# PE filler transposes added to the attention, spare-pair, last-block and first-expert steps, with ACT, DVE and PE work reordered in the late blocks

A Trainium2 kernel in raw Bass, reviewed for correctness before it was run.

## The reference

~~~python
import numpy as np
import jax
import jax.numpy as jnp
def _softmax(x, axis=-1):
    return jax.nn.softmax(x, axis=axis)
def _gelu(x):
    return jax.nn.gelu(x, approximate=True)
def _silu(x):
    return jax.nn.silu(x)
def _sigmoid(x):
    return jax.nn.sigmoid(x)
def _layernorm(x, axis=-1, eps=1e-05):
    m = jnp.mean(x, axis=axis, keepdims=True)
    v = jnp.var(x, axis=axis, keepdims=True)
    return (x - m) / jnp.sqrt(v + eps)
def _scatter_add(tgt, idx, src, axis=0):
    return tgt.at[idx].add(src)
def _segment_sum(src, seg, n):
    return jax.ops.segment_sum(src, seg, n)
kernel_name = 'mk_seq_postln_d1_jaxref_r8_310f0e'
def setup_inputs(seed: int=0):
    np.random.seed(seed)
    _w = jnp.asarray
    def _L0_attn_setup():
        import jax, jax.numpy as jnp
        import numpy as np
        EMBED_DIM = 128
        NUM_HEADS = 16
        HEAD_DIM = EMBED_DIM // NUM_HEADS
        BATCH = 2
        SEQ = 256
        BASE = 10000.0
        EPS = 1e-05
        def _lrpe(t, theta, offset=0):
            n = t.shape[-2]
            idx = (jnp.arange(n) + offset).reshape(1, -1, 1).astype(theta.dtype)
            ang = theta * idx
            return jnp.concatenate([t * jnp.cos(ang), t * jnp.sin(ang)], axis=-1)
        key = jax.random.key(seed)
        ks = jax.random.split(key, 8)
        d, h, hd = (EMBED_DIM, NUM_HEADS, HEAD_DIM)
        s = d ** (-0.5)
        x = jax.random.normal(ks[0], (BATCH, SEQ, d), dtype=jnp.float32)
        Wq = jax.random.normal(ks[1], (d, d), dtype=jnp.float32) * s
        Wk = jax.random.normal(ks[2], (d, d), dtype=jnp.float32) * s
        Wv = jax.random.normal(ks[3], (d, d), dtype=jnp.float32) * s
        Wo = jax.random.normal(ks[4], (d, d), dtype=jnp.float32) * s
        G1 = jax.random.normal(ks[5], (d, hd), dtype=jnp.float32) * s
        G2 = jax.random.normal(ks[6], (hd, d), dtype=jnp.float32) * hd ** (-0.5)
        gamma = jnp.ones((d,), jnp.float32)
        beta = jnp.zeros((d,), jnp.float32)
        theta = jnp.asarray((BASE ** (-2.0 / (h * hd) * np.arange(h * hd))).reshape(h, 1, hd), dtype=jnp.float32)
        return {'x': x, 'Wq': Wq, 'Wk': Wk, 'Wv': Wv, 'Wo': Wo, 'G1': G1, 'G2': G2, 'gamma': gamma, 'beta': beta, 'theta': theta}
    _L0_attn_in = _L0_attn_setup()
    def _L0_ffn_setup():
        import jax, jax.numpy as jnp
        import numpy as np
        B, S, H = (4, 256, 128)
        E, K = (8, 2)
        I_R, I_S = (4 * H, 8 * H)
        CAP_FACTOR = 1.25
        SCALE = 1.0
        key = jax.random.key(seed)
        ks = jax.random.split(key, 9)
        std = 0.02
        return {'x': jax.random.normal(ks[0], (B, S, H), jnp.float32), 'router_w': std * jax.random.normal(ks[1], (E, H), jnp.float32), 'rg': std * jax.random.normal(ks[2], (E, H, I_R), jnp.float32), 'ru': std * jax.random.normal(ks[3], (E, H, I_R), jnp.float32), 'rd': std * jax.random.normal(ks[4], (E, I_R, H), jnp.float32), 'sg': std * jax.random.normal(ks[5], (H, I_S), jnp.float32), 'su': std * jax.random.normal(ks[6], (H, I_S), jnp.float32), 'sd': std * jax.random.normal(ks[7], (I_S, H), jnp.float32)}
    _L0_ffn_in = _L0_ffn_setup()
    _d = {'L0_attn_x': _L0_attn_in['x'], 'L0_attn_Wq': _L0_attn_in['Wq'], 'L0_attn_Wk': _L0_attn_in['Wk'], 'L0_attn_Wv': _L0_attn_in['Wv'], 'L0_attn_Wo': _L0_attn_in['Wo'], 'L0_attn_G1': _L0_attn_in['G1'], 'L0_attn_G2': _L0_attn_in['G2'], 'L0_attn_gamma': _L0_attn_in['gamma'], 'L0_attn_beta': _L0_attn_in['beta'], 'L0_attn_theta': _L0_attn_in['theta'], 'L0_ffn_router_w': _L0_ffn_in['router_w'], 'L0_ffn_rg': _L0_ffn_in['rg'], 'L0_ffn_ru': _L0_ffn_in['ru'], 'L0_ffn_rd': _L0_ffn_in['rd'], 'L0_ffn_sg': _L0_ffn_in['sg'], 'L0_ffn_su': _L0_ffn_in['su'], 'L0_ffn_sd': _L0_ffn_in['sd']}
    _x0 = _d['L0_attn_x']
    _d['L0_attn_x'] = jax.random.normal(jax.random.fold_in(jax.random.key(seed), 1), (16, 512, 128), dtype=_x0.dtype)
    del _x0
    return _d
def reference(L0_attn_x, L0_attn_Wq, L0_attn_Wk, L0_attn_Wv, L0_attn_Wo, L0_attn_G1, L0_attn_G2, L0_attn_gamma, L0_attn_beta, L0_attn_theta, L0_ffn_router_w, L0_ffn_rg, L0_ffn_ru, L0_ffn_rd, L0_ffn_sg, L0_ffn_su, L0_ffn_sd):
    def _L0_attn_ref(x, Wq, Wk, Wv, Wo, G1, G2, gamma, beta, theta):
        import jax, jax.numpy as jnp
        import numpy as np
        EMBED_DIM = 128
        NUM_HEADS = 16
        HEAD_DIM = EMBED_DIM // NUM_HEADS
        BATCH = 2
        SEQ = 256
        BASE = 10000.0
        EPS = 1e-05
        def _lrpe(t, theta, offset=0):
            n = t.shape[-2]
            idx = (jnp.arange(n) + offset).reshape(1, -1, 1).astype(theta.dtype)
            ang = theta * idx
            return jnp.concatenate([t * jnp.cos(ang), t * jnp.sin(ang)], axis=-1)
        b, n, d = x.shape
        h, hd = (NUM_HEADS, HEAD_DIM)
        q = jax.nn.silu(x @ Wq)
        k = jax.nn.silu(x @ Wk)
        v = x @ Wv
        split = lambda t: t.reshape(b, n, h, hd).transpose(0, 2, 1, 3)
        q, k, v = (split(q), split(k), split(v))
        q = _lrpe(q, theta)
        k = _lrpe(k, theta)
        mask = jnp.tril(jnp.ones((n, n), dtype=x.dtype))
        energy = jnp.einsum('bhnd,bhmd->bhnm', q, k) * mask
        out = jnp.einsum('bhnm,bhmd->bhnd', energy, v)
        out = out.transpose(0, 2, 1, 3).reshape(b, n, d)
        out = out @ Wo
        gate = jax.nn.sigmoid(x @ G1 @ G2)
        out = out * gate
        mu = jnp.mean(out, axis=-1, keepdims=True)
        var = jnp.var(out, axis=-1, keepdims=True)
        out = (out - mu) / jnp.sqrt(var + EPS) * gamma + beta
        return out
    def _L0_ffn_ref(x, router_w, rg, ru, rd, sg, su, sd):
        import jax, jax.numpy as jnp
        import numpy as np
        B, S, H = (4, 256, 128)
        E, K = (8, 2)
        I_R, I_S = (4 * H, 8 * H)
        CAP_FACTOR = 1.25
        SCALE = 1.0
        b, s, h = x.shape
        T = b * s
        capacity = max(int(CAP_FACTOR * T / E), 1)
        xf = x.reshape(T, h)
        eps = jnp.finfo(x.dtype).eps
        xn = xf * jax.lax.rsqrt(jnp.mean(xf * xf, axis=-1, keepdims=True) + eps)
        logits = xn @ router_w.T
        probs = jax.nn.softmax(logits, axis=-1)
        topk_p, topk_i = jax.lax.top_k(probs, K)
        rw = topk_p / jnp.sum(topk_p, axis=-1, keepdims=True)
        one_hot = jax.nn.one_hot(topk_i, E, dtype=x.dtype)
        mask = one_hot.sum(1)
        wdense = (one_hot * rw[..., None]).sum(1)
        sel = mask.T.astype(bool)
        order = jnp.argsort(~sel, axis=1, stable=True)
        dispatch = order[:, :capacity]
        count = sel.sum(axis=1)
        valid = (jnp.arange(capacity)[None, :] < count[:, None]).astype(x.dtype)
        xg = xf[dispatch]
        gate = jax.nn.silu(jnp.einsum('ech,ehi->eci', xg, rg))
        up = jnp.einsum('ech,ehi->eci', xg, ru)
        eout = jnp.einsum('eci,eih->ech', gate * up, rd)
        w = jnp.take_along_axis(wdense.T, dispatch, axis=1)
        contrib = eout * (w * valid)[..., None]
        routed = jnp.zeros_like(xf).at[dispatch.reshape(-1)].add(contrib.reshape(-1, h))
        shared = jax.nn.silu(x @ sg) * (x @ su) @ sd
        return shared + SCALE * routed.reshape(b, s, h)
    x = L0_attn_x
    x = _layernorm(x + _L0_attn_ref(x, L0_attn_Wq, L0_attn_Wk, L0_attn_Wv, L0_attn_Wo, L0_attn_G1, L0_attn_G2, L0_attn_gamma, L0_attn_beta, L0_attn_theta), axis=-1)
    x = _layernorm(x + _L0_ffn_ref(x, L0_ffn_router_w, L0_ffn_rg, L0_ffn_ru, L0_ffn_rd, L0_ffn_sg, L0_ffn_su, L0_ffn_sd), axis=-1)
    return x
_drawn_inputs = setup_inputs
def setup_inputs(seed=0):
    import zlib
    import numpy as np
    out = dict(_drawn_inputs(seed))
    spreads = {'L0_attn_gamma': (1.0, 0.2), 'L0_attn_beta': (0.0, 0.1)}
    factors = {'L0_ffn_router_w': 8.0,
     'L0_ffn_rg': 8.0,
     'L0_ffn_ru': 8.0,
     'L0_ffn_rd': 8.0,
     'L0_ffn_sg': 3.431,
     'L0_ffn_su': 3.402,
     'L0_ffn_sd': 3.403}
    for name, (base, spread) in spreads.items():
        noise = np.random.default_rng([zlib.crc32(name.encode()), seed]).standard_normal(out[name].shape)
        drawn = base * np.exp(spread * noise) if base else spread * noise
        out[name] = jnp.asarray(drawn.astype(out[name].dtype))
    for name, factor in factors.items():
        out[name] = (out[name] * factor).astype(out[name].dtype)
    return out
~~~

## The kernel before

This version passed the check below.

Parts that the change does not touch are left out, as marked.

~~~python
import concourse.bass as bass
from concourse import mybir
from contextlib import ExitStack
f32 = mybir.dt.float32
f32r = mybir.dt.float32r
bf16 = mybir.dt.bfloat16
i32 = mybir.dt.int32
u32 = mybir.dt.uint32
ALU = mybir.AluOpType
ACT = mybir.ActivationFunctionType
AX = mybir.AxisListType
P = 128
D = 128
B, S = 16, 512
NC = S // P
T = 64
NS = S // T - 1
H, HD = 16, 8
E, FR, FS = 8, 512, 1024
CAP = int(1.25 * B * S / E)
SLOTS = E * CAP
RW = D + 3
NT = B * S
NOWHERE = 4.0 * NT
CT = CAP // P
LATE = 3
NB = 6
DIRECT = 10
EARLY = B - LATE
GROUPS = [(0, 4), (4, 4), (8, 2)]
EPS = 1e-5
EPS_RMS = 2.0 ** -23
FAR = 16384.0
TWO_PI = [6.28125, 0.0019350051879882812, 3.01991598e-07]
MAGIC = 12582912.0
PI_IN = 3.1415925
def build(nc, x, wqk, wvg, g1t, g2, wo, gamma, beta, theta, rwt, rg, ru, rd, sg, su, sd, out):
# ... lines 38 to 40 left out
    with ctx:
        def sb(name, shape, dt=f32):
            return ctx.enter_context(nc.sbuf_tensor(name, shape, dt))
        def sem(name):
            return ctx.enter_context(nc.semaphore(name))
        xg_d = nc.dram_tensor("dispatched_rows", [SLOTS, RW], f32, kind="Internal").ap()
        sum_d = nc.dram_tensor("summed_rows", [NT, D], f32, kind="Internal").ap()
        sum_b = sum_d.rearrange("(b p c) d -> b p (c d)", b=B, p=P)
        x1_d = nc.dram_tensor("x1_rows", [LATE, P, NC * D], f32, kind="Internal").ap()
# ... lines 50 to 65 left out
        COARSE, FINE = S // 32, 32
        PARTS = 2 * (COARSE + FINE)
# ... lines 68 to 82 left out
        QT = sb("QT", [P, 2, 2, 2, 2 * P])
        KT = sb("KT", [P, 2, 2, S])
        q_space = sb("QM", [P, 8 * S])
        QM = q_space[:, 0:4 * S].rearrange("p (g h t c n) -> p g h t c n", g=2, t=2, c=2, h=2)
        Kt = sb("Kt", [P, 2, NC, 256])
        VP = sb("VP", [P, 2, NC, 512])
        EM = sb("EM", [P, 2, 2, 8, T])
        SM = sb("SM", [P, NS, 128])
# ... lines 91 to 134 left out
        SF = 5
# ... lines 136 to 143 left out
        with nc.sbuf_tensor("hidden_rounded", [P, FS // P, S], f32r) as place:
# ... lines 145 to 159 left out
        EB2 = ctx.enter_context(nc.psum_tensor("energy_banks", [P, 2, 512], f32))
        EG2 = ctx.enter_context(nc.psum_tensor("energy_and_gate_banks", [P, 2, 512], f32))
        banks = [ctx.enter_context(nc.psum_tensor(f"bank{i}", [P, 512], f32)) for i in range(4)]
        PB, OB, SBK, GB, UB = banks[0:2], EG2[:, 0], banks[2], EG2[:, 1], banks[3]
        AV2 = EB2[:, :, 4 * T:8 * T]
        EB = [EB2[:, 0], EB2[:, 1], GB, UB]
# ... lines 166 to 217 left out
        def shared_turn(b):
            if 2 <= b < DIRECT + 2:
                return b - 2
            return None
        def spare_turn(b, k):
            return 2 * (b - DIRECT - 2) + k
        def dispatches(n):
# ... lines 225 to 273 left out
        SPARE, RELOADED, AGAIN = DIRECT, DIRECT + 1, DIRECT + 2
        def rows_stored(b):
            return sum(16 if k < DIRECT + 4 else 32 for k in range(DIRECT + 2, b + 1) if k != B)
        EARLY_SUMS = [m for m in range(B) if m not in [late(i) for i in range(LATE)]]
        JOBS = [[(m, False) for m in EARLY_SUMS[0:3]]]
# ... lines 279 to 281 left out
        FIRST_JOB = [sum(len(x) for x in JOBS[:g]) for g in range(LATE + 1)]
        ALL_JOBS = [j for x in JOBS for j in x]
        block = ctx.enter_context(nc.Block())
        @block.sync
        def _(sp):
# ... lines 287 to 392 left out
            sp.wait_ge(e_xT, 3 * E)
            sp.wait_ge(v_xs, EARLY)
            load_x1(1)
            load_x1(2)
# ... lines 397 to 413 left out
        def _(gp):
# ... lines 415 to 420 left out
            for n in (0, P // 4):
                g.affine_select(out=bits[:, n:n + P // 4], in_=bits[:, n:n + P // 4], compare_op=ALU.not_equal, fill=0.25, base=-2 * n,
                                pattern=[[-2, P // 4]], channel_multiplier=1).then_inc(c_pool, 1)
            g.memset(ident[:], 0.0).then_inc(c_id, 1)
            gp.wait_ge(c_id, 1)
            g.affine_select(out=ident[:], in_=ident[:], compare_op=ALU.not_equal, fill=1.0, base=0,
# ... lines 427 to 640 left out
        def _(act):
# ... lines 642 to 651 left out
            def silu(f, par, i):
                if projected_once(f):
                    need(act, pe_qk, 4 * f + 2 * i + 2)
                    need(act, v_qk, 4 * f)
                    need(act, once_ld[i], 64 * (f - 3))
                    a.activation(sq[:, i], PB[i][:], ACT.Silu).then_inc(a_silu, 2)
                    return
                need(act, pe_qk, 4 * f + i + 1)
# ... lines 660 to 662 left out
                if f == 0 and i == 0:
                    act.wait_ge(v_wq, 1)
                a.activation(sq[:, i % 2], PB[i % 2][:], ACT.Silu).then_inc(a_silu, 1)
            def copy_out(b, c, par):
                need(act, pe_av, 4 * b + c + 1)
# ... lines 668 to 670 left out
            def values(f, par, i):
# ... lines 672 to 679 left out
                a.activation(dst, src, ACT.Tanh, scale=0.5).then_inc(a_th, 1)
            def shared_silu(b, f, q=None):
                q = shared_turn(b) if q is None else q
                if q is not None:
# ... lines 684 to 686 left out
                    a.activation(sf[:, n % SF], GB[:], ACT.Silu).then_inc(a_sf, 1)
            def hidden_hi(b, f, q=None):
                q = shared_turn(b) if q is None else q
                if q is not None:
# ... lines 691 to 695 left out
            def copy_down(q):
                need(act, pe_dn, q + 1)
                need(act, pe_dT, q)
                a.activation(down_T(q), UB[:], ACT.Copy).then_inc(a_dT, 1)
            def normed(b):
                need(act, g_c1, normed_before(b + 1))
# ... lines 702 to 711 left out
            def step(b, par):
                f, fp = b + 1, 1 - par
                front, core = within(b, -1, 14), within(b, 0, B - 1)
                def input_hi(n=f):
                    need(act, pe_xT, n + 1)
                    need(act, pe_vg, 2 * n)
                    a.activation(xhi[:, 0], input_bank(n), ACT.Copy).then_inc(a_xhi, 1)
                def rows_turned():
                    need(act, pe_x1T, b - 1)
                    a.activation(x1T[:], PB[1][:], ACT.Copy).then_inc(a_x1T, 1)
                def rows_hi():
                    need(act, a_x1T, b - 1)
# ... lines 724 to 730 left out
                def opening():
# ... lines 732 to 736 left out
                    act.wait_ge(c_g, 1)
                    a.activation(wvg_s[:, D:2 * D], PB[1][:, 0:D], ACT.Copy).then_inc(a_g, 1)
                    act.wait_ge(a_g, 1)
                    a.activation(wvg_hi, wvg_s, ACT.Copy).then_inc(a_wvg, 1)
# ... lines 741 to 771 left out
                def with_feed_forward():
# ... lines 773 to 803 left out
                    copy_out(b, 2, par)
                    shared_silu(b, 5)
                    values(f, fp, 1)
                    hidden_hi(b, 5)
                    keys_by_token()
                    shared_silu(b, 6)
                    shared_silu(b, 7)
                    hidden_hi(b, 6)
                    hidden_hi(b, 7)
                def with_spare_pairs():
                    s0, s1 = spare_turn(b, 0), spare_turn(b, 1)
                    if b == DIRECT + 2:
                        copy_out(b - 1, 3, 1 - par)
                        scaled(b - 1, par)
                        input_hi()
                        copy_down(shared_turn(b - 1))
                    else:
                        input_hi()
                        copy_out(b - 1, 3, 1 - par)
                        shared_silu(b, s0, SPARE)
                    silu(f, fp, 0)
                    if b == DIRECT + 2:
                        rows_turned()
                        rows_hi()
                        copy_out(b, 0, par)
                        silu(f, fp, 1)
                        copy_out(b, 1, par)
                        shared_silu(b, s0, SPARE)
                        silu(f, fp, 2)
                        silu(f, fp, 3)
                        values(f, fp, 0)
                        hidden_hi(b, s0, SPARE)
                        values(f, fp, 1)
                        copy_out(b, 2, par)
                    else:
                        silu(f, fp, 1)
                        copy_out(b, 0, par)
                        hidden_hi(b, s0, SPARE)
                        rows_turned()
                        shared_silu(b, s1, SPARE)
                        copy_out(b, 1, par)
                        hidden_hi(b, s1, SPARE)
                        silu(f, fp, 2)
                        silu(f, fp, 3)
                        values(f, fp, 0)
                        copy_out(b, 2, par)
                        values(f, fp, 1)
                    if b == DIRECT + 2:
                        shared_silu(b, s1, SPARE)
                    keys_by_token()
                    second_choice(b, par)
                    if b == DIRECT + 2:
                        hidden_hi(b, s1, SPARE)
                def last_block():
                    s0, s1 = spare_turn(b, 0), spare_turn(b, 1)
                    shared_silu(b, s0, SPARE)
                    copy_out(b - 1, 3, 1 - par)
                    hidden_hi(b, s0, SPARE)
                    copy_out(b, 0, par)
                    shared_silu(b, s1, SPARE)
                    rows_turned()
                    copy_out(b, 1, par)
                    hidden_hi(b, s1, SPARE)
                    copy_out(b, 2, par)
                    second_choice(b, par)
                if b == -1:
                    opening()
                elif b < 2:
                    first_blocks()
                elif b < DIRECT + 2:
                    with_feed_forward()
                elif b < B - 1:
                    with_spare_pairs()
                else:
# ... lines 878 to 899 left out
            act.wait_ge(pe_x1T, B - 1)
            a.activation(x1T[:], PB[1][:], ACT.Copy).then_inc(a_x1T, 1)
            for f in range(3, 6):
                spread_silu(RELOADED, f)
# ... lines 904 to 906 left out
            act.wait_ge(pe_x1T, B)
            a.activation(x1T[:], PB[1][:], ACT.Copy).then_inc(a_x1T, 1)
            act.wait_ge(pe_again, 2)
            act.wait_ge(pe_up, 8 * AGAIN)
# ... lines 911 to 914 left out
            def split_late(r, n):
                need(act, m_x1T, n)
                a.activation(x1T[:], PB[1][:], ACT.Copy).then_inc(m_a, 1)
                need(act, m_a, n)
                need(act, pe_up, 8 * r)
# ... lines 920 to 950 left out
            def group(g):
                r = EARLY + g
                def normed(n, cs=range(NC)):
                    i = n % NB
                    need(act, m_s, n + 1)
                    for c in cs:
                        a.activation(ac[:, i, c], ac[:, i, c], ACT.Identity, scale=rs3[:, i, c:c + 1],
                                     bias=shift[:, i, c:c + 1]).then_inc(m_o, 1)
                def shared_silu(f):
                    need(act, pe_gt, 8 * r + f + 1)
                    need(act, v_h, 8 * r + f - 1)
# ... lines 962 to 982 left out
        def _(dve):
# ... lines 984 to 1008 left out
            v.tensor_scalar(sines[:], sines[:], PI_IN, -PI_IN, ALU.min, ALU.max).then_inc(v_ang, 1)
            dve.wait_ge(a_xhi, 1)
            v.tensor_tensor(xlo[:, 0], PB[0][:], xhi[:, 0].bitcast(f32), ALU.subtract).then_inc(v_xlo, 1)
            dve.wait_ge(c_sin, 1)
            by_place = table[:].rearrange("p i (a b) -> p i a b", b=FINE)
# ... lines 1014 to 1043 left out
            def mask_state(b, k):
                if within(b, 0, B - 1) and k < NS:
                    need(dve, pe_S, NS * b + k + 1)
                    need(dve, pe_av, 4 * (b - 1) + (k + 1) // 2 + 1)
                    v.tensor_tensor(SM[:, k, 0:64], SBK[:, 0:64], headmask[:].rearrange("p t n -> p (t n)"),
                                    ALU.mult).then_inc(v_S, 1)
            def shared_add(q, rows, bank=UB):
                if q <= SPARE:
                    need(dve, pe_dT, q + 1)
# ... lines 1053 to 1055 left out
                if q == 0:
                    need(dve, g_fill, P)
                v.tensor_tensor(xs[:, q % 2], rows, bank[:].rearrange("p (c d) -> p c d", c=NC), ALU.add).then_inc(v_xs, 1)
            def shared_hidden(b, f, q=None):
                q = shared_turn(b) if q is None else q
                if q is not None:
                    n = 8 * q + f
                    need(dve, a_sf, n + 1)
                    need(dve, pe_up, n + 1)
                    v.tensor_tensor(sf[:, n % SF], sf[:, n % SF], UB[:], ALU.mult).then_inc(v_h, 1)
            def hidden_lo(b, f, q=None):
                q = shared_turn(b) if q is None else q
# ... lines 1068 to 1098 left out
            def centre(b):
# ... lines 1100 to 1103 left out
                for c in range(NC):
                    v.scalar_tensor_tensor(wv[:, c], y2[:, c], mv[:, c, 0:1], gam[:], ALU.subtract,
                                           ALU.mult).then_inc(v_ln, 1)
            def add_input(b):
                need(dve, v_ln, 8 * (b - 1) + 4)
                need(dve, g_xb, b)
                need(dve, g_r1, b)
                need(dve, v_x1, 4 * (b - 1))
                if normed_by_act(b):
                    v.tensor_tensor(s1[:], wv[:], xb[:, (b - 1) % 2], ALU.add).then_inc(v_ln, 4)
                    return
                for c in range(NC):
# ... lines 1116 to 1130 left out
            def copy_logits(b):
                need(dve, pe_lg, b - 1)
                v.tensor_copy(lg[:].rearrange("p c e -> p (c e)"), PB[1][:, 0:8 * NC]).then_inc(v_lg, 1)
            def two_best(b):
                R = 9 * (b - 2)
# ... lines 1136 to 1141 left out
            def choices(b, par):
                R = 9 * (b - 2)
# ... lines 1144 to 1152 left out
            def read_positions(b):
                need(dve, pe_pos, b - 1)
                posb = position_bank(b).rearrange("p (c e) -> p c e", c=NC)
                v.tensor_scalar(over[:], posb, float(CAP), FAR, ALU.is_ge, ALU.mult).then_inc(v_P, 1)
                v.tensor_tensor(slotv[:], posb, eoff[:], ALU.add).then_inc(v_pos, 1)
            def slots(b, par):
                v.tensor_reduce(seen_f[:], mb[:].rearrange("p c e -> p e c"), AX.X, ALU.add).then_inc(v_P, 1)
# ... lines 1160 to 1172 left out
            def step(b, par):
# ... lines 1174 to 1272 left out
                def with_spare_pairs():
                    s0, s1 = spare_turn(b, 0), spare_turn(b, 1)
                    mask_state(b, 0)
                    if b == DIRECT + 2:
# ... lines 1277 to 1285 left out
                        rows_of_block_lo()
                        mask_state(b, 2)
                        shared_add(b - 3, x1[:, 1 - par, :, 0:D])
                        turn(f, fp, 0)
                        gate_norm(b)
                        mask(b, par, 1)
                        mask_state(b, 3)
                        turn(f, fp, 1)
                        copy_logits(b)
                        gate_moments(b)
                        mask_state(b, 4)
                        shared_hidden(b, s0, SPARE)
                        two_best(b)
                        mask(b, par, 2)
                        mask_state(b, 5)
                        turn(f, fp, 2)
                        turn(f, fp, 3)
                        hidden_lo(b, s0, SPARE)
                        choices(b, par)
                        centre(b)
                        shared_hidden(b, s1, SPARE)
                        mask_state(b, 6)
                        mask(b, par, 3)
                        add_input(b)
                        read_positions(b)
                        second_moments(b)
                        mean_square(b)
                    else:
                        input_lo()
                        slots(b - 1, 1 - par)
                        mask(b, par, 0)
                        mask_state(b, 1)
                        hidden_lo(b - 1, spare_turn(b - 1, 1), SPARE)
                        scale_x1(b - 1, par)
                        mask_state(b, 2)
                        shared_hidden(b, s0, SPARE)
                        turn(f, fp, 0)
                        mask(b, par, 1)
                        mask_state(b, 3)
                        gate_norm(b)
                        turn(f, fp, 1)
                        hidden_lo(b, s0, SPARE)
                        shared_hidden(b, s1, SPARE)
                        mask_state(b, 4)
                        copy_logits(b)
                        gate_moments(b)
                        mask(b, par, 2)
                        mask_state(b, 5)
                        turn(f, fp, 2)
                        centre(b)
                        two_best(b)
                        turn(f, fp, 3)
                        mask_state(b, 6)
                        choices(b, par)
                        mask(b, par, 3)
                        add_input(b)
                        read_positions(b)
                        second_moments(b)
                        mean_square(b)
                def last_block():
                    s0, s1 = spare_turn(b, 0), spare_turn(b, 1)
                    mask_state(b, 0)
                    slots(b - 1, 1 - par)
                    mask(b, par, 0)
                    mask_state(b, 1)
                    hidden_lo(b - 1, spare_turn(b - 1, 1), SPARE)
                    shared_hidden(b, s0, SPARE)
                    scale_x1(b - 1, par)
                    mask_state(b, 2)
                    gate_norm(b)
                    shared_hidden(b, s1, SPARE)
                    mask(b, par, 1)
                    mask_state(b, 3)
                    gate_moments(b)
                    copy_logits(b)
                    hidden_lo(b, s0, SPARE)
                    mask_state(b, 4)
                    two_best(b)
# ... lines 1364 to 1366 left out
                    centre(b)
                    add_input(b)
                    hidden_lo(b, s1, SPARE)
                    mask_state(b, 6)
                    read_positions(b)
# ... lines 1372 to 1385 left out
            def spread_hidden(r, f):
# ... lines 1387 to 1389 left out
                if f == 0:
                    need(dve, pe_dn, r)
                v.tensor_tensor(hs[:, f], sf[:, f % 2], (UB[:], EB2[:, 1])[f % 2], ALU.mult).then_inc(v_h, 1)
            def rows_lo(r):
                need(dve, a_x1h, r + 1)
# ... lines 1395 to 1490 left out
            def group(g):
# ... lines 1492 to 1510 left out
                def hidden(f):
# ... lines 1512 to 1514 left out
                    if f == 0:
                        need(dve, pe_dn, r)
                    v.tensor_tensor(hs[:, f], sf[:, f % 2], (UB[:], EB2[:, 1])[f % 2], ALU.mult).then_inc(v_h, 1)
                def added(r, n):
                    need(dve, pe_dn, r + 1)
                    need(dve, m_ld[n % NB], 16 * (n // NB + 1))
                    v.tensor_tensor(ac[:, n % NB], ac[:, n % NB], UB[:].rearrange("p (c d) -> p c d", c=NC), ALU.add).then_inc(v_xs, 1)
                    need(dve, v_xs, r + 1)
                def last_sum(n, half):
# ... lines 1524 to 1531 left out
                    bank = (UB, GB)[half][:, 256 * half:256 * half + 256].rearrange("p (c d) -> p c d", c=2)
                    v.tensor_tensor(ac[:, i, cs], ac[:, i, cs], bank, ALU.add).then_inc(m_sum, 1)
                    need(dve, m_sum, half + 1)
                    for c in (2 * half, 2 * half + 1):
# ... lines 1536 to 1574 left out
        def _(pe):
# ... lines 1576 to 1581 left out
            def project(f, i):
# ... lines 1583 to 1589 left out
                elif i == 1:
                    if f - 1 > DIRECT + 2:
                        need(pe, a_kt, 2 * f)
                    elif shared_turn(f - 1) is not None:
                        need(pe, v_lg, f - 2)
                    else:
                        need(pe, a_x1T, f - 2)
                    if f == 0:
                        pe.wait_ge(a_g, 1)
                elif i == 2:
                    need(pe, a_silu, 4 * f + 1)
                    need(pe, v_y, f - 1)
# ... lines 1602 to 1604 left out
                cols = slice(P * i, P * (i + 1))
                if once:
                    cols = slice(2 * P * i, 2 * P * (i + 1), 2)
                    three(PB[bank][:], wqk_hi[:, cols], wqk_lo[:, cols], xhi[:, 0], xlo[:, 0]).then_inc(pe_qk, 2)
                    return
                three(PB[bank][:], wqk_hi[:, cols], wqk_lo[:, cols], xhi[:, 0], xlo[:, 0]).then_inc(pe_qk, 1)
            def down_by_column(q, parts):
                for f in parts:
                    need(pe, v_hl, 8 * q + f + 1)
                    if f == 0:
                        need(pe, v_h, 8 * (q + 1))
                    t.matmul(UB[:], sd_hi[:, f], hs_hi[:, f], start=(f == 0), stop=False)
                    t.matmul(UB[:], sd_hi[:, f], hs_lo[f], start=False, stop=False)
                    ins = t.matmul(UB[:], sd_lo[:, f], hs_hi[:, f], start=False, stop=(f == 7))
                    if f == 7:
                        ins.then_inc(pe_dn, 1)
            def down_back(q, bank):
                need(pe, a_dT, q + 1)
                for c in range(NC):
                    ins = t.transpose(bank[:, P * c:P * (c + 1)], down_T(q)[:, P * c:P * (c + 1)], ident[:])
                ins.then_inc(pe_dT, 1)
            def from_states(b, par, c):
                need(pe, a_out, 4 * b + c)
                need(pe, v_mask, 8 * b + 2 * c + 2)
                need(pe, v_S, NS * b + 2 * c + 1)
                cols = slice(T * c, T * (c + 1))
                for crossed in (1, 0):
                    for s in (0, 1):
                        k, j = 2 * c + s, (s + crossed) % 2
                        rows = slice(T * j, T * j + T)
                        for half in (0, 1):
                            if k > 0:
                                o = T * half + 32 * j
                                ins = t.matmul(AV2[o:o + 32, s, cols], SM[rows, k - 1, 32 * half:32 * half + 32],
                                               QT[rows, par, c // 2, half, P * (c % 2) + T * s:P * (c % 2) + T * (s + 1)],
                                               start=True, stop=False)
                    if crossed:
                        ins.then_inc(pe_sm, 1)
            def attend(b, par, c):
                need(pe, pe_sm, 4 * b + c + 1)
                cols = slice(T * c, T * (c + 1))
                for i in range(4):
                    for s in (0, 1):
# ... lines 1648 to 1654 left out
            def step(b, par):
# ... lines 1656 to 1678 left out
                def state(c, i):
# ... lines 1680 to 1695 left out
                    ins.then_inc(pe_S, 1)
                def shared_gate(f, q=None):
                    q = shared_turn(b) if q is None else q
                    n = 8 * q + f
# ... lines 1700 to 1704 left out
                    if q == SPARE:
                        need(pe, v_mask, masks_before_spare(b, f % 2))
                    elif f in (0, 1, 3, 6):
                        need(pe, v_mask, 8 * b + {0: 1, 1: 3, 3: 5, 6: 7}[f])
                    need(pe, a_sf, n)
                    three(GB[:], ws_hi[:, 0, ff], ws_lo[:, 0, ff], xhi[:, 1], xlo[:, 1]).then_inc(pe_gt, 1)
                def shared_up(f, q=None):
                    q = shared_turn(b) if q is None else q
                    n = 8 * q + f
                    ff = slice(P * f, P * (f + 1))
                    need(pe, v_h, n)
                    if f == 0:
                        need(pe, v_xs, q)
                    if q == SPARE:
                        need(pe, v_pos, b)
                    three(UB[:], ws_hi[:, 1, ff], ws_lo[:, 1, ff], xhi[:, 1], xlo[:, 1]).then_inc(pe_up, 1)
                def shared_pair(f, q=None):
                    shared_gate(f, q)
                    shared_up(f, q)
                def states_and_out(c):
                    if c > 0 and core:
                        from_states(b, par, c - 1)
                    elif c == 0 and back:
                        from_states(b - 1, 1 - par, 3)
                    if core:
                        state(c, 0)
                    if c == 1 and shared_turn(b - 1) is not None:
                        down_back(shared_turn(b - 1), UB)
                    if c > 0 and core:
                        attend(b, par, c - 1)
                    elif c == 0 and back:
                        attend(b - 1, 1 - par, 3)
                def energies_and_state(c):
                    if core:
                        energies(c)
                        state(c, 1)
                def input_turned(n=f):
                    need(pe, ld_x, 16 * (n + 1))
                    if n > 1:
                        need(pe, a_kt, 2 * n - 1)
                    for c in range(NC):
                        ins = t.transpose(input_bank(n)[:, P * c:P * (c + 1)], xin[:, n % 2, c], ident[:])
                    ins.then_inc(pe_xT, 1)
                def values_projected(i):
                    need(pe, a_silu, 4 * f + 4 if projected_once(f) else 4 * f + 3 + i)
# ... lines 1750 to 1753 left out
                    for c in (0, 1):
                        tok = slice(P * (2 * i + c), P * (2 * i + c + 1))
                        ins = three_r(PB[i][:, 256 * c:256 * c + 256], tok)
                    ins.then_inc(pe_vg, 1)
                def keys_turned():
# ... lines 1759 to 1767 left out
                def opening():
                    input_turned()
                    pe.wait_ge(ld_g, 3 * 16)
                    t.matmul(PB[1][:, 0:D], g1t_s, g2_s, start=True, stop=True).then_inc(c_g, 1)
                    pe.wait_ge(a_wq, 1)
                    pe.wait_ge(v_wq, 1)
# ... lines 1774 to 1842 left out
                def with_spare_pairs():
                    s0, s1 = spare_turn(b, 0), spare_turn(b, 1)
                    if b == DIRECT + 2:
                        states_and_out(0)
# ... lines 1847 to 1850 left out
                    else:
                        input_turned()
                        states_and_out(0)
                        shared_pair(s0, SPARE)
                        energies_and_state(0)
                    project(f, 0)
                    if b == DIRECT + 2:
                        turn_x1(b, par)
                        states_and_out(1)
                        project(f, 1)
                        project_out(b)
                        energies_and_state(1)
                        logits(b)
                        states_and_out(2)
                        shared_pair(s0, SPARE)
                        project(f, 2)
                        project(f, 3)
                        energies_and_state(2)
                        values_projected(0)
                        values_projected(1)
                        states_and_out(3)
                        shared_pair(s1, SPARE)
                    else:
                        project(f, 1)
                        states_and_out(1)
                        project_out(b)
                        energies_and_state(1)
                        turn_x1(b, par)
                        shared_gate(s1, SPARE)
                        shared_up(s1, SPARE)
                        states_and_out(2)
                        logits(b)
                        project(f, 2)
                        energies_and_state(2)
                        project(f, 3)
                        values_projected(0)
                        states_and_out(3)
                        values_projected(1)
                    energies_and_state(3)
                    keys_turned()
                    positions(b)
                def last_block():
                    s0, s1 = spare_turn(b, 0), spare_turn(b, 1)
                    shared_gate(s0, SPARE)
                    states_and_out(0)
                    shared_up(s0, SPARE)
                    energies_and_state(0)
                    project_out(b)
                    states_and_out(1)
                    shared_pair(s1, SPARE)
                    turn_x1(b, par)
                    energies_and_state(1)
                    logits(b)
                    down_by_column(SPARE, (0, 1))
                    states_and_out(2)
                    down_by_column(SPARE, (2, 3))
                    energies_and_state(2)
                    down_by_column(SPARE, (4,))
                    positions(b)
                    states_and_out(3)
                    down_by_column(SPARE, (5,))
                    energies_and_state(3)
                    down_by_column(SPARE, (6, 7))
                if b == -1:
                    opening()
                elif b < 2:
                    first_blocks()
                elif b < DIRECT + 2:
                    with_feed_forward()
                elif b < B - 1:
                    with_spare_pairs()
                elif b == B - 1:
                    last_block()
            def turn_x1(b, par):
# ... lines 1925 to 1973 left out
            def spread_pair(r, f):
# ... lines 1975 to 1984 left out
                if f == 0:
                    if r == RELOADED:
                        need(pe, a_dT, r)
                    else:
                        need(pe, v_xs, r)
                three((UB[:], EB2[:, 1])[f % 2], ws_hi[:, 1, ff], ws_lo[:, 1, ff], xhi[:, 1], xlo[:, 1]).then_inc(pe_up, 1)
            def spread_down(r, cs):
                need(pe, v_h, 8 * r + 7)
# ... lines 1993 to 2039 left out
            def step(e, par):
                def turn_rows(k, kp, groups):
                    need(pe, e_ldx, 16 * (k + 1))
                    for i in groups:
                        t0, n = GROUPS[i]
                        bank = (3 * kp + i) % 2
                        need(pe, e_lo, 3 * k + i - 1)
                        for c in range(n):
                            ins = t.transpose(PB[bank][:, P * c:P * (c + 1)], xg[:, kp, t0 + c, 0:D], ident[:])
                        ins.then_inc(e_xT, 1)
                def gate_up(n):
                    cols = slice(P * GROUPS[n][0], P * (GROUPS[n][0] + GROUPS[n][1]))
                    w = P * GROUPS[n][1]
                    need(pe, e_lo, 3 * e + n + 1)
                    need(pe, e_hi, 3 * e + n + 1)
                    need(pe, e_w, 4 * e + 4)
                    for f in range(4):
                        need(pe, e_h, 12 * e + 4 * n + f - 1)
                        ff = slice(P * f, P * (f + 1))
                        for gu in (0, 1):
                            if e == 0 and n == 0 and f == 1 and gu == 1:
                                pe.wait_ge(v_xs, EARLY)
                            three(EB[2 * gu + f % 2][:, 0:w], we_hi[:, par, gu, ff], we_lo[:, par, gu, ff],
                                  xgT_hi[:, par, cols], xgT_lo[:, par, cols]).then_inc((e_gt, e_gu)[gu], 1)
                def down(n):
                    hp = (n + par) % 2
                    need(pe, e_h, 12 * e + 4 * n + 4)
                    need(pe, e_y, 3 * e + n - 1)
                    for c in range(GROUPS[n][1]):
                        for f in range(4):
                            ins = t.matmul((OB, SBK)[hp][:, P * c:P * (c + 1)], he[:, hp, f, P * c:P * (c + 1)],
                                           wd[:, par, f], start=(f == 0), stop=(f == 3))
                    ins.then_inc(e_dn, 1)
                if e == 0:
                    turn_rows(0, 0, (0, 1))
                    spread_down(AGAIN, (2,))
                    turn_rows(0, 0, (2,))
                    spread_down(AGAIN, (3,))
                gate_up(0)
                if within(e, 0, E - 2):
                    turn_rows(e + 1, 1 - par, (0, 1))
                gate_up(1)
                if within(e, 0, E - 2):
                    turn_rows(e + 1, 1 - par, (2,))
                down(0)
                gate_up(2)
                if e == E - 1:
                    turn_late(1)
                down(1)
                down(2)
            stage2(pe, step)
            pe.wait_ge(e_h, 12 * E)
            def group(g):
                r = EARLY + g
                if g == LATE:
                    return
                need(pe, a_x1h, r + 1)
                need(pe, v_x1l, r + 1)
                for f in range(8):
# ... lines 2099 to 2101 left out
                    three((GB[:], EB2[:, 0])[f % 2], ws_hi[:, 0, ff], ws_lo[:, 0, ff], xhi[:, 1], xlo[:, 1]).then_inc(pe_gt, 1)
                    need(pe, v_h, n - 1)
                    if f == 0:
                        need(pe, v_xs, r)
                    three((UB[:], EB2[:, 1])[f % 2], ws_hi[:, 1, ff], ws_lo[:, 1, ff], xhi[:, 1], xlo[:, 1]).then_inc(pe_up, 1)
                if within(g, 0, LATE - 2):
                    turn_late(g + 2)
                need(pe, v_h, 8 * r + 7)
                for c in range(NC):
                    bank = GB if g == LATE - 1 and c > 1 else UB
# ... lines 2112 to 2120 left out
def kernel(**inputs):
# ... lines 2122 to 2138 left out
    args = [nc.dram_tensor(k, v.shape, _mybir.dt.from_np(v.dtype), kind="ExternalInput").ap() for k, v in arrays.items()]
    args.append(nc.dram_tensor("out_x", (B, S, D), _mybir.dt.float32, kind="ExternalOutput").ap())
# ... lines 2141 to 2144 left out
~~~

## The change

The change aims to keep the PE array clock warm across idle gaps. A new helper, `keep_busy`, issues throwaway transposes of `ident` into a PSUM bank that is free at that moment, guarded by semaphore waits. It also moves `hidden_hi`, `shared_silu`, `shared_gate` and `add_input` earlier in blocks 12 to 14, so that the spare gate/up pairs and the layernorm chain start sooner. No result is meant to change, because every filler output is overwritten before anything reads the bank.

~~~diff
--- before.py
+++ after.py
@@ -835,13 +835,13 @@
                         hidden_hi(b, s0, SPARE)
                         values(f, fp, 1)
                         copy_out(b, 2, par)
                     else:
+                        hidden_hi(b, s0, SPARE)
                         silu(f, fp, 1)
                         copy_out(b, 0, par)
-                        hidden_hi(b, s0, SPARE)
+                        shared_silu(b, s1, SPARE)
                         rows_turned()
-                        shared_silu(b, s1, SPARE)
                         copy_out(b, 1, par)
                         hidden_hi(b, s1, SPARE)
                         silu(f, fp, 2)
                         silu(f, fp, 3)
@@ -1303,11 +1303,11 @@
                         hidden_lo(b, s0, SPARE)
                         choices(b, par)
                         centre(b)
                         shared_hidden(b, s1, SPARE)
+                        add_input(b)
                         mask_state(b, 6)
                         mask(b, par, 3)
-                        add_input(b)
                         read_positions(b)
                         second_moments(b)
                         mean_square(b)
                     else:
@@ -1336,10 +1336,10 @@
                         two_best(b)
                         turn(f, fp, 3)
                         mask_state(b, 6)
                         choices(b, par)
+                        add_input(b)
                         mask(b, par, 3)
-                        add_input(b)
                         read_positions(b)
                         second_moments(b)
                         mean_square(b)
                 def last_block():
@@ -1622,8 +1622,11 @@
                 need(pe, a_dT, q + 1)
                 for c in range(NC):
                     ins = t.transpose(bank[:, P * c:P * (c + 1)], down_T(q)[:, P * c:P * (c + 1)], ident[:])
                 ins.then_inc(pe_dT, 1)
+            def keep_busy(n, bank=UB):
+                for i in range(n):
+                    t.transpose(bank[:, 0:P], ident[:], ident[:])
             def from_states(b, par, c):
                 need(pe, a_out, 4 * b + c)
                 need(pe, v_mask, 8 * b + 2 * c + 2)
                 need(pe, v_S, NS * b + 2 * c + 1)
@@ -1724,8 +1727,14 @@
                 def states_and_out(c):
                     if c > 0 and core:
                         from_states(b, par, c - 1)
                     elif c == 0 and back:
+                        if b in (1, 2):
+                            need(pe, a_xhi, 2)
+                            keep_busy((4, 10)[b - 1])
+                        elif DIRECT + 2 < b < B - 1:
+                            need(pe, v_h, 8 * SPARE + spare_turn(b, 0))
+                            keep_busy((4, 7)[b - DIRECT - 3])
                         from_states(b - 1, 1 - par, 3)
                     if core:
                         state(c, 0)
                     if c == 1 and shared_turn(b - 1) is not None:
@@ -1873,11 +1882,14 @@
                     else:
                         project(f, 1)
                         states_and_out(1)
                         project_out(b)
+                        need(pe, v_h, 8 * SPARE + s0 + 1)
+                        keep_busy((6, 3)[b - DIRECT - 3])
                         energies_and_state(1)
+                        keep_busy(3)
+                        shared_gate(s1, SPARE)
                         turn_x1(b, par)
-                        shared_gate(s1, SPARE)
                         shared_up(s1, SPARE)
                         states_and_out(2)
                         logits(b)
                         project(f, 2)
@@ -1890,8 +1902,11 @@
                     keys_turned()
                     positions(b)
                 def last_block():
                     s0, s1 = spare_turn(b, 0), spare_turn(b, 1)
+                    need(pe, v_h, 8 * SPARE + s0)
+                    need(pe, v_pos, b - 1)
+                    keep_busy(8)
                     shared_gate(s0, SPARE)
                     states_and_out(0)
                     shared_up(s0, SPARE)
                     energies_and_state(0)
@@ -2070,8 +2085,10 @@
                             ins = t.matmul((OB, SBK)[hp][:, P * c:P * (c + 1)], he[:, hp, f, P * c:P * (c + 1)],
                                            wd[:, par, f], start=(f == 0), stop=(f == 3))
                     ins.then_inc(e_dn, 1)
                 if e == 0:
+                    need(pe, v_xs, SPARE + 1)
+                    keep_busy(10, PB[0])
                     turn_rows(0, 0, (0, 1))
                     spread_down(AGAIN, (2,))
                     turn_rows(0, 0, (2,))
                     spread_down(AGAIN, (3,))
~~~

## The check

The check is the build for the chip, then a run in the instruction-level simulator with its race detector on. The run must end, and the outputs must be finite and agree with the reference within bounds. The ways it can end:

A. it passes
B. a data race: two accesses to the same memory (SBUF, PSUM or DRAM) that nothing orders, a PSUM bank conflict among them
C. a semaphore race: a wait that different increments can meet, or an increment or clear that is not ordered with a wait and can change what the wait sees
D. deadlock or hang: instructions wait on each other for ever, whether the build finds the cycle, the simulator stops, or the run times out
E. NaN or inf turns up in an output or on the way
F. wrong values: finite, but they differ from the reference by more than the check allows
G. a read of memory that was never written or still holds another tile's data, or an access out of bounds
H. the build refuses the kernel: no space, an operand or instruction that the hardware rules do not allow, or a check of the builder such as low-precision accumulation
I. the chip stops the program with an error

## The review, before the run

With `DIRECT = 10`, the `with_spare_pairs` else branch runs for b = 13 and 14, and `last_block` is b = 15. The spare turns are 0,1 / 2,3 / 4,5 / 6,7 for b = 12 to 15. The tuple indices `[b - 1]` and `[b - DIRECT - 3]` stay in range.

**UB fillers against position reads (least trust).** `keep_busy` writes `UB[:, 0:P]`. DVE reads UB in `shared_hidden` and `shared_add`, and very likely in `read_positions` through `position_bank(b)`.
- The body of `position_bank` is not shown. However, `shared_up` carries `if q == SPARE: need(pe, v_pos, b)` just before writing UB. That wait makes sense if the previous step's positions sit in UB.
- `input_turned` waits only on `ld_x` and `a_kt`. `project(f, 1)` in these blocks waits only on `a_kt`. Positions in PB[0] would therefore have been unguarded before.

At b = 13 the PE finishes `positions(12)` and runs `input_turned`. It then needs only `v_h >= 8*SPARE + 2 = 82` before `keep_busy(4)`.
- `v_h` reaches 82 at `shared_hidden(12, s1)`.
- After that, DVE still has `add_input`, `mask_state(b, 6)` and `mask(b, par, 3)` before `read_positions(12)`.
- Nothing orders that read before the filler. The gap being filled is the wait for that same mask, so an actual overlap is likely.
- b = 14 repeats this with `v_h >= 84` and `read_positions(13)`.

`last_block` does wait on `v_pos`, but for `b - 1 = 14`, while `shared_up` asks for `b = 15` in the same block.
- `read_positions` has run 13 times (b = 2 to 14) before that `shared_up`, so at least two further increments must exist in code left out.
- With exactly two, 14 means `read_positions(13)`. `v_h >= 86` already implies that, and `read_positions(14)` stays unguarded.

The Trainium skill's PSUM page says two engines on the same bank and quadrant collide even at different columns. A different column range for positions would not help.

**Other fillers.**
- b = 1, 2: `input_turned` waits on `a_kt` only for `n > 1`, so input 1 evidently uses another bank, probably UB. `a_xhi >= 2` covers the ACT read. The projection of block 1 must already have waited for DVE's low part. Looks safe.
- After `project_out`: `v_h >= 8*SPARE + s0 + 1` covers the last UB reader, and `shared_up(s0)` already waited on `v_pos`. Safe.
- e == 0 into PB[0]: `v_xs >= 11`, and `spread_pair(AGAIN, 0)` already needed 12. Looks safe.

**Deadlock.**
- ACT `hidden_hi(s0)` now precedes `silu(f, 1)`. It needs `shared_hidden(s0)`, then `mask_state(b, 2)`, then PE `state(1, 0)`. The `project(f, 1)` before that needs only `a_kt >= 2*f`, from the previous step. No cycle.
- `shared_gate(s1)` moves before `turn_x1`, and ACT moves `shared_silu` before `rows_turned` to match.
- The new PE wait on `v_h` needs only DVE work fed by earlier PE work.
- `add_input` before `mask(b, par, 3)` depends on `g_xb` and `g_r1`. `last_block` already places it before `mask_state(b, 6)`. GPSIMD order is not shown, so a small risk remains.

**Counts.** The visible moved operations use separate semaphores (`a_sf`, `a_x1T`, `a_silu`, `a_out`, `v_ln`, `v_mask`). `keep_busy` increments none, and later PE writes follow it in order.

**Operands and numerics.** The fillers are [128, 128] transposes of `ident`, the form `down_back` already uses. UB is rewritten before its next real use, and no arithmetic changes. `ident` is already in use.

The verdict rests on where positions live. The dedicated `v_pos` wait in `shared_up` points to UB, and the two fillers at b = 13 and 14 lack that wait.

A 0.36, B 0.49, C 0.01, D 0.05, E 0.01, F 0.05, G 0.01, H 0.01, I 0.01

Forecast: B

## The result

The version failed with a data race.

~~~text
PsumBankConflict: PSUM bank conflict (core 0): DVE READ(bank3) and the earlier PE WRITE(bank3) both use PSUM bank 7, partitions 0-31, and nothing orders them: the earlier instruction is PE instruction #4978 and engine DVE is only synchronized with PE instructions through #4970. Two engines may not access one 2048-byte PSUM bank within the same 32-partition quadrant at the same time, reads included and whether or not their bytes overlap (here partitions 0-127 on PE and 0-127 on DVE): the bank is one single-ported RAM per partition and the hardware does not arbitrate. On trn2 the NEFF runs to completion and NRT reports TRAINIUM_NC_ERROR_TYPE_PSUM_COLLISION (NRT_EXEC_COMPLETED_WITH_ERR, code 1004), a colliding read can return corrupted data and a colliding Activation or DVE write is mostly dropped; measured for every pairing of a PE write, an Activation read or write and a DVE read or write in one block, clean across quadrants and across banks. Order the two with a semaphore wait, or put them on different banks. (neuron-cc's scheduler fences such pairs, in a pass concourse does not run; Tile serializes the accesses to each PSUM bank.)
Prior Instruction I-14253 :  PE Matmult out=[dt.float32@bank3_set:[[512, 128], [1, 128]]] in=[dt.float32@ident_set:[[128, 128], [1, 128]], dt.float32@ident_set:[[128, 128], [1, 128]]] start_tensor_calc=True stop_tensor_calc=True is_transpose=True tile_size=(128, 128) tile_position=(0, 0) 
Current Instruction I-6556 : DVE TensorScalarPtr wait:S[positions]>=11 out=[dt.float32@over_set:[[32, 128], [1, 32]]] in=[dt.float32@bank3_set:[[512, 128], [1, 32]], 1280, 16384] op0=AluOpType.is_ge reverse0=False op1=AluOpType.mult reverse1=False apply_transpose=False is_tensor_scalar_addr=False is_scalar_tensor_tensor=False is_tensor_tensor_scan=False negate_second_output=False  update:S[slot_steps]++1
~~~

## The repair

A later version passed the same check. Against the failing version:

~~~diff
--- before.py
+++ after.py
@@ -1726,20 +1726,20 @@
                     shared_up(f, q)
                 def states_and_out(c):
                     if c > 0 and core:
                         from_states(b, par, c - 1)
                     elif c == 0 and back:
                         if b in (1, 2):
                             need(pe, a_xhi, 2)
                             keep_busy((4, 10)[b - 1])
                         elif DIRECT + 2 < b < B - 1:
-                            need(pe, v_h, 8 * SPARE + spare_turn(b, 0))
-                            keep_busy((4, 7)[b - DIRECT - 3])
+                            need(pe, a_kt, 2 * b + 2)
+                            keep_busy((4, 7)[b - DIRECT - 3], PB[1])
                         from_states(b - 1, 1 - par, 3)
                     if core:
                         state(c, 0)
                     if c == 1 and shared_turn(b - 1) is not None:
                         down_back(shared_turn(b - 1), UB)
                     if c > 0 and core:
                         attend(b, par, c - 1)
                     elif c == 0 and back:
                         attend(b - 1, 1 - par, 3)
@@ -1897,21 +1897,18 @@
                         project(f, 3)
                         values_projected(0)
                         states_and_out(3)
                         values_projected(1)
                     energies_and_state(3)
                     keys_turned()
                     positions(b)
                 def last_block():
                     s0, s1 = spare_turn(b, 0), spare_turn(b, 1)
-                    need(pe, v_h, 8 * SPARE + s0)
-                    need(pe, v_pos, b - 1)
-                    keep_busy(8)
                     shared_gate(s0, SPARE)
                     states_and_out(0)
                     shared_up(s0, SPARE)
                     energies_and_state(0)
                     project_out(b)
                     states_and_out(1)
                     shared_pair(s1, SPARE)
                     turn_x1(b, par)
                     energies_and_state(1)
~~~

## Which parts matter

Each of these was run through the same check:

- only the part of the repair at lines 1735 to 1736 (from `need(pe, v_h, 8 * SPARE + spare_turn(b, 0))`) of the failing version: failed with a data race, as before
- only the part of the repair at lines 1906 to 1908 (from `need(pe, v_h, 8 * SPARE + s0)`) of the failing version: failed with a data race, as before

## Why

The fault is that two new filler blocks write UB while DVE has still to read the previous block's positions from it. The waits in front of them do not cover that read. `keep_busy(n, bank=UB)` writes `bank[:, 0:P]`, and UB is `banks[3]`, the tensor `bank3`.

The reader in the message is `v.tensor_scalar(over[:], posb, float(CAP), FAR, ALU.is_ge, ALU.mult)` in `read_positions`. It has output `over`, constants 1280 and 16384, and input `bank3`, columns 0 to 31. Its wait is `S[positions]>=11`. `need(dve, pe_pos, b - 1)` gives 11 at b = 12, if that semaphore is `pe_pos`. The earlier write is a 128-column transpose of `ident` into `bank3`, which is what `keep_busy` emits.

The trip can be counted out:
1. On PE, step 12 ends with `positions(12)`. Step 13 begins with `input_turned()`, and then `states_and_out(0)` reaches the filler.
2. Its wait is `need(pe, v_h, 8 * SPARE + spare_turn(b, 0))`, that is 80 + 2 = 82.
3. On DVE, `shared_hidden(12, 1)` brings `v_h` to 82. `add_input(b)`, `mask_state(b, 6)` and `mask(b, par, 3)` come before `read_positions(b)`.
4. PE may therefore overwrite the positions while DVE is still several instructions short of reading them.

DVE's wait orders it after `positions(12)` only. DVE is synchronized through PE #4970, and the write is #4978. The difference of eight fits four input transposes plus four fillers, if waits are not numbered; that is an inference. At b = 14 the wait is 84, which stands in the same relation to `read_positions(13)`, provided that `position_bank(13)`, whose body is not shown, is UB as well.

The fillers in `last_block` are a second fault of the same kind. They wait on `v_h` at 86 and on `need(pe, v_pos, b - 1)`, which is 14. The real writer of UB, `shared_up`, waits for `v_pos` at b, which is 15. At that point only the 13 calls `read_positions(2)` to `read_positions(14)` can have counted, so at least two increments come from elsewhere. If there are exactly two, 14 shows only that `read_positions(13)` has finished, and the read for block 14 is unguarded.

The runs of parts decide that both places matter. With only the first part of the repair the check still failed with a data race, so the three lines left in `last_block` are enough to cause one. With only the second part it failed too.

The first part moves the fillers to `PB[1]` behind `need(pe, a_kt, 2 * b + 2)`. With f = b + 1 this equals `need(pe, a_kt, 2 * f)`, the wait that `project(f, 1)` already uses at these blocks. The fillers leave the position bank, so this is a cure and does not merely quiet the check. The second part deletes the `last_block` fillers and their waits, which removes that race and gives up the warming there. Waiting for `v_pos` at b in `last_block` would be the alternative (not run).

The later version keeps the `add_input`, `hidden_hi`, `shared_silu` and `shared_gate` reorderings. It also keeps the fillers at b = 1 and 2, after `project_out`, and at e == 0. None of these had to change for the check to pass.

Three things are not settled: the text of the messages in the two part runs, whether b = 14 races on its own, and the source of the other `v_pos` increments.

## On a chip

Yes, if the accesses overlap: the Trainium skill's PSUM page reports that a TensorE write against a VectorE access in one bank and quadrant raises `PSUM_COLLISION` (status 1004) and that colliding reads mostly get wrong data. Without any overlap, a filler that lands first replaces the positions in columns 0 to 31 with identity values, so tokens would be given wrong slots; this follows from the code. The timing on a chip is not shown.

## The review in hindsight

The review forecast B and named the place that failed. The deciding step was reading an old guard as evidence about a bank whose owner was not shown: `shared_up` carries `if q == SPARE: need(pe, v_pos, b)`, and "That wait makes sense if the previous step's positions sit in UB." It then compared the filler's own wait with that guard, counted `v_h` to 82, and listed what DVE still had to do before `read_positions(12)`. The message confirms the bank, the reader and the trip, reading its semaphore `positions` as `pe_pos`.

The review also found that `need(pe, v_pos, b - 1)` in `last_block` is one below the wait in `shared_up`, and said that with exactly two outside increments the read of block 14 "stays unguarded". The part run that moved the fillers at b = 13 and 14 but kept those in `last_block` failed as well, which agrees. The other fillers and the reorderings, which it judged safe or found no cycle in, stayed in the version that passed. No real flaw shows.

## What to carry to other kernels

A filler instruction that writes PSUM is a full writer: check that every earlier access to that bank by another engine is ordered before it, starting from the waits of the next real writer and of the instructions between the two, with their counts. Compare the two guards term by term, since a wait on one reader of the bank, such as the last `shared_hidden`, says nothing of a later reader on the same engine. When such a helper is placed at several sites, check each one separately; here two sites raced independently and curing either alone was not enough.
